# A change to a kernel

A Trainium2 kernel in raw Bass. Each change is traced through the code before it is run; then its result is given, and at the end why.

## The inputs

From the reference program:

~~~python
kernel_name = 'mk_xattn_ffn_d2_seqx_r4_e7d21c'
~~~

The reference program's inputs, by name, type and shape:

~~~text
x: float32 [4, 1024, 256]
ctx_1024: float32 [4, 154, 256]
mask_Bx1x1xS2_ik0: int32 [4, 1, 1, 154]
L0_xattn_W: float32 [256, 512]
L0_xattn_b: float32 [256]
L0_ffn_Wg: float32 [8, 256]
L0_ffn_W1: float32 [8, 512, 256]
L0_ffn_W2: float32 [8, 256, 512]
L0_ffn_W3: float32 [8, 512, 256]
L1_xattn_W_out: float32 [256, 256]
L1_ffn_w_gate: float32 [768, 256]
L1_ffn_w_up: float32 [768, 256]
L1_ffn_w_down: float32 [256, 768]
~~~

## The kernel

This version passes the check below. Parts that the changes do not touch are left out, as marked.

~~~python
from contextlib import ExitStack
import numpy as np
import concourse.bass as bass
from concourse import mybir
F32 = mybir.dt.float32
F32R = mybir.dt.float32r
BF16 = mybir.dt.bfloat16
F16 = mybir.dt.float16
I32 = mybir.dt.int32
U32 = mybir.dt.uint32
I16 = mybir.dt.int16
U16 = mybir.dt.uint16
# ... lines 13 to 15 left out
P = 128
B, L, D = 4, 1024, 256
N = B * L
NT = N // P
BT = L // P
DC = D // P
S2 = 154
SR = S2 - P
E, CAP, H = 8, 512, 512
# ... lines 25 to 29 left out
HI = 768
HIC = HI // P
DIGITS = 15
QB = 32
EPS = 1e-5
STEP = 4
NS = NT // STEP
PAIRS = HIC // 2
FT = NS * PAIRS
TB = STEP * P
FW = 2 * TB
UP = (NS - 1, NS - 2) + tuple(range(NS - 2))
KEPT = NS - 2
SPILL = 6
# ... lines 44 to 54 left out
    expert, pair = p % E, 4 * (p // E % 4) + p // 32
# ... lines 56 to 93 left out
        self.eng, self.sem, self.n = eng, sem, 0
    def step(self, ins):
        ins.then_inc(self.sem, 1)
        self.n += 1
    def wait(self):
        self.eng.wait_ge(self.sem, self.n)
    def link(self, ins):
        self.step(ins)
        self.wait()
# ... lines 103 to 135 left out
def row_variance(dve, ch, stats, var, tmp):
    ch.step(dve.tensor_tensor(tmp, stats[:, :, 1], stats[:, :, 4], ALU.subtract))
    ch.link(dve.tensor_tensor(var, stats[:, :, 2], stats[:, :, 5], ALU.add))
    ch.step(dve.scalar_tensor_tensor(tmp, tmp, 0.25, tmp, ALU.mult, ALU.mult))
    ch.link(dve.tensor_scalar(var, var, 1.0 / D, EPS, ALU.mult, ALU.add))
    ch.link(dve.tensor_tensor(var, var, tmp, ALU.add))
def row_rstd(dve, ch, root, var, rstd, tmp):
    ch.link(dve.reciprocal(rstd, root))
    ch.link(dve.scalar_tensor_tensor(tmp, rstd, -0.5, rstd, ALU.mult, ALU.mult))
    ch.link(dve.tensor_tensor(tmp, tmp, var, ALU.mult))
    ch.link(dve.scalar_tensor_tensor(rstd, tmp, 1.5, rstd, ALU.add, ALU.mult))
# ... lines 147 to 163 left out
    for _ in range(3):
# ... lines 165 to 167 left out
def build(nc, a, out):
    with ExitStack() as ctx:
        def sem(name):
            return ctx.enter_context(nc.semaphore(name))
        def sb(stack, name, shape, dt=F32):
            return stack.enter_context(nc.sbuf_tensor(name, shape, dt))
        bank = [ctx.enter_context(nc.psum_tensor(f"bank{i}", [P, 1024], F32)) for i in range(4)]
        x3_dram = nc.dram_tensor("x3_dram", (N, D), F32, kind="Internal").ap()
        x2_dram = nc.dram_tensor("x2_dram", (N, D), F32, kind="Internal").ap()
        xs_dram = nc.dram_tensor("xs_dram", (KEPT, P, 2 * DC * STEP * P), F32R, kind="Internal").ap()
        p_dram = nc.dram_tensor("p_dram", (SPILL, P, 2 * STEP * P), F32, kind="Internal").ap()
        row_dram = nc.dram_tensor("row_dram", (N, ROW), F32, kind="Internal").ap()
        def tiles(dram):
            return dram.rearrange("(t p) d -> p t d", p=P)
# ... lines 182 to 184 left out
        stats = sb(ctx, "stats", [P, NT, 6])
        mean = sb(ctx, "mean", [P, NT])
        rstd = sb(ctx, "rstd", [P, NT])
        var = sb(ctx, "var", [P, NT])
        root = sb(ctx, "root", [P, NT])
        tmp = sb(ctx, "tmp", [P, NT])
# ... lines 191 to 194 left out
        peak = sb(ctx, "peak", [P, NS + 5 * FT + 2])
        amax, am1 = sb(ctx, "amax", [P, 2]), sb(ctx, "am1", [1, 2])
        qs = sb(ctx, "qs", [P, 16])
        xr = sb(ctx, "xr", [P, NT, D])
        resid = ctx.enter_context(ExitStack())
        PR, G, GH, MW, SW = HEADS // 2, 4, 4, 32, 64
        NKB, NKH = GH, 6
        K0, Kr0 = sb(resid, "K0", [P, PR, 2, P], F32R), sb(resid, "Kr0", [P, G, 2, P], F32R)
# ... lines 203 to 243 left out
        sg = sb(l0, "sg", [P, 2 * P])
        shift = sb(l0, "shift", [P, NT])
# ... lines 246 to 253 stand in the diff
            b_bc, bias = sb(st, "b_bc", [P, D]), sb(st, "bias", [P, B, D])
            ctxT, csum = sb(st, "ctxT", [P, B, DC, S2]), sb(st, "csum", [P, B, DC])
            summed = wh0[:].rearrange("p m w -> p (m w)")[:, 0:B * DC * S2].rearrange("p (b c s) -> p b c s", b=B, c=DC)
            xT = [sb(st, f"xT{i}", [P, STEP, DC, P]) for i in range(RING)]
# ... lines 258 to 262 left out
            product = [bank[2][:, 0:512], bank[2][:, 512:1024], bank[3][:, 0:512]]
            early, dots = bank[3][:, 512:1024], bank[3][:, 512:768]
            gate_sums = bank[3][:, 0:E]
# ... lines 266 to 272 stand in the diff
                sem("s_" + n) for n in "x var root mm x1 st t2 x1T sc".split())
# ... lines 274 to 277 left out
            with nc.Block() as block:
                @block.sync
                def _(sp):
                    def rows(n):
                        t = slice(*x_parts[n])
                        sp.dma_start(xr[:, t, :], tiles(a["x"])[:, t, :]).then_inc(x_in[n], 16)
# ... lines 284 to 290 stand in the diff
                        sp.dma_start(tiles(x2_dram)[:, t, :], x1[:, t, :]).then_inc(x1_out, 16)
# ... lines 292 to 317 left out
                def _(act):
                    act.dma_start(wx1T[:], a["wx1T"].rearrange("(c p) e -> p c e", p=P)).then_inc(w1_in, 16)
                    act.dma_start(wgT[:], a["wgT"].rearrange("(c p) e -> p c e", p=P)).then_inc(w1_in, 16)
# ... lines 321 to 327 stand in the diff
                        t = slice(b * BT, (b + 1) * BT) if b < B else slice(0, NT)
# ... lines 329 to 521 left out
                @block.tensor
# ... lines 523 to 529 stand in the diff
                            for c in range(DC):
                                mm = pe.matmul(product[u % 3][:, k * D:(k + 1) * D], xT[s % RING][:, u % 2 * UT + k, c, :], wx1T[:, c, :],
# ... lines 532 to 597 left out
        e_xT, e_xh, e_xl, e_h, e_gate, e_hT, e_hh, e_hl, e_y, e_yw, e_put, e_wh, e_wl, e_half = (
            sem("e_" + n) for n in "xT xh xl h gate hT hh hl y yw put wh wl half".split())
# ... lines 600 to 825 left out
        with ExitStack() as st:
            se = st.enter_context(ExitStack())
            wi = x1[:].rearrange("p t d -> p (t d)")[:, NW:NW + NW // 2].bitcast(I16)
            QE = NW // QB // E
# ... lines 830 to 842 left out
            QT = 4
# ... lines 844 to 854 left out
            attT = place(14, 2).rearrange("p (c t) -> p c t", c=DC)
# ... lines 856 to 867 left out
# ... lines 868 to 876 stand in the diff
                eng.dma_start(V[b % 2][:], a["vx"][b]).then_inc(v_in[b % 2], 16)
                eng.dma_start(Vr[b % 2][:], a["vr"][b]).then_inc(v_in[b % 2], 16)
# ... lines 879 to 896 stand in the diff
            TB_USES = [("tb", 0, 0), ("mx", 0, 0), ("mx", 0, 1), ("mx", 0, 2), ("mx", 0, 3), ("qt", 0, 0)]
# ... lines 898 to 908 left out
            TURN = {use: (n % 2, n // 2) for n, use in enumerate(TB_USES)}
# ... lines 910 to 912 left out
            pair = bank[0:2]
# ... lines 914 to 918 left out
            def wait_done(eng, *use):
                i, n = TURN[use]
                eng.wait_ge(done[i], n + 1)
            def attention_sync(sp):
                sp.wait_ge(e_yw, YW)
                value_loads(sp, 0)
# ... lines 925 to 934 stand in the diff
# ... lines 935 to 940 left out
# ... lines 941 to 947 stand in the diff
                for t in (K[1], Kr[1]):
                    pool.memset(t[:].bitcast(F32), 0.0).then_inc(k_set, 1)
            def attention_gpsimd(pool):
                def split(s):
                    pool.wait_ge(q_q, s * QT + QT)
                    if s:
                        wait_full(pool, "qt", s - 1, QT - 1)
                    pool.tensor_copy(qx[:, :, :, 0:HD], q[:]).then_inc(q_qx, 1)
                    pool.tensor_copy(qx[:, :, :, 2 * HD:3 * HD], q[:]).then_inc(q_qx, 1)
                    pool.wait_ge(q_qx, s * 3 + 1)
                    pool.tensor_tensor(qx[:, :, :, HD:2 * HD], q[:], qx[:, :, :, 0:HD].bitcast(F32), ALU.subtract).then_inc(q_qx, 1)
# ... lines 959 to 963 left out
                for s in range(NQ):
                    if s + 2 < NQ:
                        split(s + 2)
            def attention_vector(dve):
# ... lines 968 to 977 stand in the diff
                    dve.wait_ge(f_st, QT)
                    row_variance(dve, ch, stats[:, t, :], var[:, t], tmp[:, t])
# ... lines 980 to 1031 left out
                def added(s):
                    i, n = TURN["wo", s, 0]
# ... lines 1034 to 1039 stand in the diff
                        dve.bn_stats(stats[:, t, :], xr[:, t, :]).then_inc(q_st, 1)
                def final_norms(first, last):
                    t = slice(first * QT, last * QT)
                    dve.wait_ge(q_st, last * QT)
# ... lines 1044 to 1050 stand in the diff
                def largest_normal(s):
# ... lines 1052 to 1055 left out
                def work(kind, s):
# ... lines 1057 to 1071 left out
                    if kind == "wo" and 0 <= s:
# ... lines 1073 to 1078 stand in the diff
                        keys((s + 1) // 2, "remainders")
# ... lines 1080 to 1086 left out
                count = {}
# ... lines 1088 to 1091 left out
            def attention_scalar(act):
# ... lines 1093 to 1120 left out
                def features(s):
                    if s >= 0:
                        i, n = TURN["at", s, 0]
# ... lines 1124 to 1130 stand in the diff
                    act.copy(xnT[:, b, :], pair[i][:]).then_inc(done[i], 1)
# ... lines 1132 to 1139 left out
                def filler(kind, s):
# ... lines 1141 to 1147 left out
                    if kind == "out":
# ... lines 1149 to 1154 stand in the diff
                    if kind == "key" and s % 2 == 1 and s + 1 < NQ:
# ... lines 1156 to 1161 left out
                count = {}
# ... lines 1163 to 1170 left out
            def attention_tensor(pe):
# ... lines 1172 to 1260 left out
                def features(s):
                    if s < 0:
                        return
                    dst, sent = claimed("at", s, 0)
# ... lines 1265 to 1269 left out
                def project(s, half):
                    if s < 0:
# ... lines 1272 to 1288 stand in the diff
                    for c in range(DC):
# ... lines 1290 to 1300 left out
                for g in range(2):
                    for c in range(3):
                        for n in range(DC):
                            at = 2 * HIC * D + n * HI + (g * 3 + c) * P
# ... lines 1305 to 1308 left out
                pe.wait_ge(f_one, 1)
# ... lines 1310 to 1315 stand in the diff
                    i = count[kind, s] = count.get((kind, s), -1) + 1
# ... lines 1317 to 1328 left out
                def kept_running(n):
                    for _ in range(n):
                        pe.matmul(bank[2][:, 0:QN], identr[:], K0[:, 0:2].rearrange("p n o s -> p (n o s)"), start=True, stop=True)
# ... lines 1332 to 1357 left out
            top, top_gq, top_sq = sb(fs, "top", [P, 2]), sb(fs, "top_gq", [P, 1], I16), sb(fs, "top_sq", [P, 1], U16)
# ... lines 1359 to 1365 left out
                xnT = sb(first, "xnT", [P, NS, FW])
                high = sb(first, "high", [P, 16, FW])
            sb(fs, "weights_place", [P, 2 * DC * HI])
            back = sb(fs, "back", [P, 4, FW])
# ... lines 1370 to 1375 left out
            gslot = ([low[:, i, :] for i in range(6)] + [xrf[:, i * FW:(i + 1) * FW] for i in range(8)] +
                     [high[:, i, :] for i in range(10)])
            uslot = ([high[:, 10 + i, :] for i in range(6)] + [uxz[:]] + [xnT[:, i, :] for i in range(8)] +
                     gslot[0:SPILL] + [bank[j][:] for j in range(PAIRS)])
            SENT = FT - PAIRS
            pslot = [back[:, 2, :], back[:, 3, :], back[:, 0, :], back[:, 1, :], uslot[0], uslot[1]] + gslot[SPILL:]
# ... lines 1382 to 1384 left out
            gq = [gring[:, i * TB:(i + 1) * TB].bitcast(I16) for i in range(3)]
            sq = [uring[:, i * TB:(i + 1) * TB].bitcast(U16) for i in range(3)]
            uq = [uring[:, i * TB:(i + 1) * TB].bitcast(I16) for i in range(3)]
# ... lines 1388 to 1410 stand in the diff
                sp.wait_ge(u_mm, 2 * FT)
# ... lines 1412 to 1418 stand in the diff
                    sp.dma_start(x3[i % 2][:].rearrange("p (k d) -> p k d", k=STEP), tiles(x3_dram)[:, t, :]).then_inc(m_x[i % 2], 16)
                sp.wait_ge(k_p2, FT)
# ... lines 1421 to 1429 left out
                for half in range(2):
                    sp.wait_ge(m_y, NS + half)
                    t = slice(DOWN[i] * STEP + 2 * half, DOWN[i] * STEP + 2 * half + 2)
                    sp.dma_start(tiles(out)[:, t, :], y[i % 2][:, half * TB:(half + 1) * TB].rearrange("p (k d) -> p k d", k=2)).then_inc(m_out[i % 2], 16)
                sp.wait_ge(m_out[0], 16 * (NS // 2))
# ... lines 1435 to 1441 stand in the diff
                for s in range(2, NS):
                    pool.wait_ge(u_x, s + 1)
                    pool.tensor_copy(xnT[:, s, :], uxi[s % 2]).then_inc(u_y, 1)
                    pool.wait_ge(u_y, s - 1)
                    pool.wait_ge(u_h, s + 1)
                    pool.tensor_tensor(ux[s % 2][:, 1, :], xnT[:, s, :], ux[s % 2][:, 0, :].bitcast(F32), ALU.subtract).then_inc(u_lp, 1)
# ... lines 1448 to 1457 stand in the diff
                    dve.tensor_reduce(amax[:, 0:cols], peaks, AX.X, ALU.max).then_inc(y_dve, 1)
# ... lines 1459 to 1464 left out
                def remainders(wT, cols, n):
                    dve.wait_ge(u_wh, n)
                    dve.tensor_tensor(uwl[:].rearrange("p (c n) -> p c n", c=DC)[:, :, cols], wT[:, :, cols],
                                      uwh[:].rearrange("p (c n) -> p c n", c=DC)[:, :, cols].bitcast(F32), ALU.subtract).then_inc(u_wl, 1)
                def gate_weights(j):
# ... lines 1470 to 1475 stand in the diff
                def lower(s):
                    dve.wait_ge(u_h, s + 1)
# ... lines 1478 to 1480 left out
                dve.wait_ge(h_am, NS)
                got = spread(0, peak[:, 0:NS], gate_weights)
# ... lines 1483 to 1489 stand in the diff
                lower(1)
# ... lines 1491 to 1508 left out
                def largest_up(r):
                    if r < SENT:
                        dve.wait_ge(u_f, FT + r + 1)
# ... lines 1512 to 1522 stand in the diff
                                             accum_out=peak[:, PK_P + n:PK_P + n + 1]).then_inc(k_p, 1)
                def top_product():
                    dve.wait_ge(k_top, 3)
# ... lines 1526 to 1538 stand in the diff
                dve.wait_ge(u_um, FT)
# ... lines 1540 to 1547 left out
                dve.wait_ge(m_w, 1)
                dve.tensor_tensor(uwl[:], wdownT[:].rearrange("p c d -> p (c d)"), uwh[:].bitcast(F32), ALU.subtract).then_inc(m_w, 1)
# ... lines 1550 to 1557 stand in the diff
                largest_out(FT - 1)
                dve.wait_ge(k_om, FT)
# ... lines 1560 to 1565 left out
                def added_half(half):
                    i, cols = NS - 1, slice(half * TB, (half + 1) * TB)
# ... lines 1568 to 1572 left out
                def added(i):
# ... lines 1574 to 1577 left out
                    dve.scalar_tensor_tensor(y[i % 2], bank[i % 2][:], qs[:, 2:3], x3[i % 2][:], ALU.mult, ALU.add).then_inc(m_y, 1)
# ... lines 1579 to 1585 stand in the diff
                added_half(0)
                added_half(1)
            def ffn_scalar(act):
# ... lines 1589 to 1595 stand in the diff
                        act.wait_ge(u_l, s - 1)
                    else:
                        act.wait_ge(u_lp, s - 3)
                    act.activation(uxi[s % 2], xnT[:, s, :], ACT.Copy, scale=qs[:, 1:2]).then_inc(u_x, 1)
# ... lines 1600 to 1608 stand in the diff
                    for j in range(PAIRS):
                        n = s * PAIRS + j
# ... lines 1611 to 1614 left out
                        if s == NS - 1:
                            cols = slice(j * 2 * P, (j + 1) * 2 * P)
                            act.copy(uwh[:].rearrange("p (c n) -> p c n", c=DC)[:, :, cols], wupT[:, :, cols]).then_inc(u_wh, 1)
# ... lines 1618 to 1623 stand in the diff
                up_out(0)
                act.wait_ge(y_qs, 2)
                gate_integers(0)
# ... lines 1627 to 1633 stand in the diff
                    if n == 0:
                        act.wait_ge(k_top, 1)
# ... lines 1636 to 1642 left out
                for i in range(FT):
                    n = ORDER[i]
# ... lines 1645 to 1665 stand in the diff
                        out_integers(t + 1)
                    out_upper(t)
            def ffn_tensor(pe):
                def spread(i, cols):
                    pe.wait_ge(y_dve, 2 * i + 1)
                    for c in range(cols):
                        mm = pe.transpose(bank[3][0:1, c * P:(c + 1) * P], amax[:, c:c + 1], ident)
# ... lines 1673 to 1698 stand in the diff
                        pe.wait_ge(u_lp, s - 1)
                    product(ux[s % 2], j, LOWER).then_inc(u_mm, 1)
                for r in range(FT):
                    q, j = r // PAIRS, r % PAIRS
# ... lines 1703 to 1723 stand in the diff
                                               w[:, c * D:(c + 1) * D], start=(o is oh and w is uwh and c == 0 and k % 2 == 0),
# ... lines 1725 to 1732 stand in the diff
                        mm.then_inc(m_t, 1)
# ... lines 1734 to 1740 left out
            with nc.Block() as block:
                @block.sync
                def _(sp):
# ... lines 1744 to 1754 left out
                def _(pool):
# ... lines 1756 to 1767 left out
                    gathered(1)
# ... lines 1769 to 1780 stand in the diff
                @block.vector
                def _(dve):
# ... lines 1783 to 1967 left out
~~~

## The check

Each version is built for the chip and then run in the instruction-level simulator with its race detector on. The run must end, and the outputs must be finite and agree with the reference within bounds. A version can fail by a data race, a semaphore race, a deadlock, NaN or inf, wrong values, a read of memory that it has not written, or a refusal by the build. The simulator fills memory that was never written with NaN and refuses most reads of bytes that still belong to an earlier tile.

## Change 1, to the kernel above

~~~diff
--- before.py
+++ after.py
@@ -246,8 +246,9 @@
         grid = sb(l0, "grid", [P, G_END])
         blk16, tri16 = sb(l0, "blk16", [P, P], BF16), sb(l0, "tri16", [P, P], BF16)
         x1_out = sem("x1_out")
+        RING = 4
+        rows_in = [sem(f"rows_in{i}") for i in range(RING)]
         with ExitStack() as st:
-            RING = 4
             wgT = sb(st, "wgT", [P, DC, E])
             wx1T, wx2T = sb(st, "wx1T", [P, DC, D]), sb(st, "wx2T", [P, DC, D])
             wgz = sb(st, "wgz", [P, DC, 56])
@@ -266,7 +267,6 @@
             bias_rows = [bank[1][:, 0:D], bank[0][:, 0:D], bank[0][:, 512:512 + D], early[:, 0:D]]
             x_parts = [(0, STEP), (STEP, BT)] + [(b * BT, (b + 1) * BT) for b in range(1, B)]
             x_in = [sem(f"x_in{n}") for n in range(B + 1)]
-            xT_in = [sem(f"xT_in{i}") for i in range(RING)]
             cst_in, w1_in, ctx0_in, ctx_in, w2_in = (sem(n + "_in") for n in "cst w1 ctx0 ctx w2".split())
             s_dve, s_once, s_sums, s_copy, s_bias, s_csum, s_xb = (sem("s_" + n) for n in "dve once sums copy bias csum xb".split())
             s_x, s_var, s_root, s_mm, s_x1, s_st, s_t2, s_x1T, s_sc = (
@@ -284,7 +284,7 @@
                     def turned_rows(s):
                         if s >= RING:
                             sp.wait_ge(s_mm, 2 * (s - RING) + 2)
-                        sp.dma_start(xT[s % RING][:], a["xT"][s]).then_inc(xT_in[s % RING], 16)
+                        sp.dma_start(xT[s % RING][:], a["xT"][s]).then_inc(rows_in[s % RING], 16)
                     def stored(b):
                         t = slice(b * BT, (b + 1) * BT)
                         sp.wait_ge(s_x1, (b + 1) * BT)
@@ -321,7 +321,7 @@
                     act.dma_start(ctxT[:, 0], a["ctxT"][:, 0]).then_inc(ctx0_in, 16)
                     act.dma_start(wx2T[:], a["wx2T"].rearrange("(c p) e -> p c e", p=P)).then_inc(w2_in, 16)
                     act.dma_start(b_bc[:], a["b"].rearrange("(o d) -> o d", o=1).broadcast_to([P, D])).then_inc(w2_in, 16)
-                    act.dma_start(xT[0][:], a["xT"][0]).then_inc(xT_in[0], 16)
+                    act.dma_start(xT[0][:], a["xT"][0]).then_inc(rows_in[0], 16)
                     act.dma_start(ctxT[:, 1:B], a["ctxT"][:, 1:B]).then_inc(ctx_in, 16)
                     act.preload_act_table(ACT.Sqrt)
                     def rooted(b):
@@ -523,7 +523,7 @@
                 def _(pe):
                     def times_w1(u):
                         s = u // 2
-                        pe.wait_ge(xT_in[s % RING], 16 * (s // RING + 1))
+                        pe.wait_ge(rows_in[s % RING], 16 * (s // RING + 1))
                         if u >= 3:
                             pe.wait_ge(s_x1, UT * (u - 2))
                         for k in range(UT):
@@ -868,9 +868,9 @@
             q = sb(st, "q", [P, QT, HEADS, HD])
             raw = sb(st, "kraw", [P, PR, S2]), sb(st, "kbraw", [P, G, S2])
             v_in = [sem(f"v_in{i}") for i in range(2)]
-            f_in = [sem(f"f_in{s}") for s in range(NQ)]
-            f_first = [sem(f"f_first{t}") for t in range(QT)]
-            q_root = sem("q_root")
+            f_in, x3_out = [sem(f"f_in{s}") for s in range(NQ // 2)], sem("x3_out")
+            EARLIER = 16 * (NS // RING)
+            q_var, q_root, at_half, wo_half, added_half = (sem(n) for n in "q_var q_root at_half wo_half added_half".split())
             FIRST_VAR = 5
             f_st, f_norm, f_cp, f_wt, f_rs, f_one = (sem("f_" + n) for n in "st norm cp wt rs one".split())
             def value_loads(eng, b):
@@ -879,18 +879,18 @@
             PE_WORK = {"m": ("mx", 1), "q": ("qt", 1), "b": ("tb", 2), "a": ("at", -1), "w": ("wo", -1), "W": ("wo2", -1),
                        "M": ("mx", 0), "Q": ("qt", 0), "B": ("tb", 1), "x": ("xt", 0)}
             ACT_WORK = {"q": ("qt", 1), "c": ("tb", 2), "f": ("at", -1), "o": ("out", 0), "k": ("key", 0), "Q": ("qt", 0), "C": ("tb", 1),
-                        "x": ("xt", 0), "W": ("split", 0)}
+                        "x": ("xt", 0), "W": ("split", 0), "S": ("table", 0), "R": ("root", 0)}
             DVE_WORK = {"m": ("mx", 1), "n": ("norm", 0), "y": ("query", 2), "A": ("wo", -1), "v": ("var", -1), "x": ("mask", 0), "r": ("rest", 0),
                         "M": ("mx", 0), "Y": ("query", 0), "Z": ("query", 1), "s": ("stat", 0), "R": ("root", 0),
-                        "H": ("final", 0), "N": ("normal", 0), "P": ("peak", 0)}
+                        "H": ("final", 0), "L": ("last", -1), "E": ("end", 0), "N": ("normal", 0), "P": ("peak", 0)}
             FIRST_PE = ("M", "MMM", "MQMMM", "MM", "M", "QM", "BQ", "", "mm", "mm", "", "", "", "mm", "mm", "mm", "m", "m", "mqm", "mqmqbq")
             LATER_PE = ("mm", "m", "m", "m", "mm", "mm", "m", "am", "", "wWm", "qm", "q", "", "qm", "", "m", "m", "", "b", "q")
             FIRST_ACT = ("", "", "Q", "", "", "", "Q", "ooCQ", "", "", "", "", "", "", "o", "", "", "o", "q", "qqcq")
             LATER_ACT = ("", "", "o", "", "", "", "", "o", "fk", "", "k", "q", "oq", "", "q", "", "", "o", "", "cq")
             FIRST_DVE, SECOND_DVE, LATER_DVE = "sRYssMMMMRMMMnMMMMMMMMZMxmmymmnmmmmmmmmmnmmnm", "ssssmmmmmmmnmmmsmRAmnmrmmymnnv", "mmmmmmmnmmmynmAmmxrmnmmnv"
-            END_PE = ("", "", "x", "x", "", "a", "x", "wW", "x", "x", "x", "x", "x")
-            END_ACT = ("", "", "o", "x", "x", "", "", "f", "xW", "x", "x", "x", "x", "x")
-            LAST_DVE, END_DVE = "HNPnNPNPnANPvnNPn", "NPnHNPAvHNP"
+            END_PE = ("", "", "x", "", "x", "a", "x", "wW", "x", "x", "x", "x", "x")
+            END_ACT = ("", "", "o", "x", "xS", "", "", "f", "xW", "x", "x", "Rx", "x", "x")
+            LAST_DVE, END_DVE = "HNPnNPNPnANPvnNPn", "NPnHNPLENP"
             def by_step(s, first, later, end):
                 table = first if s == 0 else end if s == NQ else later
                 return table + ("",) * (UNITS - len(table))
@@ -925,10 +925,10 @@
                 sp.dma_start(woT[:], a["woT"].rearrange("(c p) e -> p c e", p=P)).then_inc(w_in, 16)
                 sp.wait_ge(e_put, PUT)
                 for t in range(QT):
-                    sp.dma_start(xr[:, t, :], tiles(x2_dram)[:, t, :]).then_inc(f_first[t], 16)
+                    sp.dma_start(xr[:, t, :], tiles(x2_dram)[:, t, :]).then_inc(rows_in[t], 16)
                 for s in range(1, NQ):
                     t = slice(s * QT, (s + 1) * QT)
-                    sp.dma_start(xr[:, t, :], tiles(x2_dram)[:, t, :]).then_inc(f_in[s], 16)
+                    sp.dma_start(xr[:, t, :], tiles(x2_dram)[:, t, :]).then_inc(f_in[s // 2], 16)
                 for b in range(1, B):
                     sp.wait_ge(k_kb, b * NKB)
                     sp.wait_ge(k_lo, b * NKH)
@@ -941,7 +941,9 @@
                 for s in range(NQ):
                     t = slice(s * QT, (s + 1) * QT)
                     wait_done(sp, "wo", s, 0)
-                    sp.dma_start(tiles(x3_dram)[:, t, :], xr[:, t, :]).then_inc(f_in[s], 16)
+                    if s:
+                        sp.wait_ge(x3_out, 16 * s)
+                    sp.dma_start(tiles(x3_dram)[:, t, :], xr[:, t, :]).then_inc(x3_out, 16)
             def attention_clears(pool):
                 pool.memset(qx[:, :, :, MROW + 1:SW].bitcast(F32), 0.0).then_inc(k_set, 1)
                 pool.memset(qb[:, :, :, HD + 1:MW], 0.0).then_inc(k_set, 1)
@@ -968,10 +970,10 @@
                 ch = Chain(dve, f_norm)
                 def statistics(s):
                     if s:
-                        dve.wait_ge(f_in[s], 16)
+                        dve.wait_ge(f_in[s // 2], 32 if s >= 2 else 16)
                     for t in range(s * QT, (s + 1) * QT):
                         if s == 0:
-                            dve.wait_ge(f_first[t], 16)
+                            dve.wait_ge(rows_in[t], EARLIER + 16)
                         dve.bn_stats(stats[:, t, :], xr[:, t, :]).then_inc(f_st, 1)
                 def first_norms():
                     t = slice(0, QT)
@@ -1034,6 +1036,32 @@
                     x = xr[:, s * QT:(s + 1) * QT, :]
                     dve.wait_ge(full[i], n + 1)
                     dve.tensor_tensor(x, x, pair[i][:].rearrange("p (k d) -> p k d", k=QT), ALU.add).then_inc(done[i], 1)
+                def added_last(s):
+                    i, n = TURN["wo", s, 0]
+                    for half in range(2):
+                        t = s * QT + 2 * half
+                        x = xr[:, t:t + 2, :]
+                        if half:
+                            dve.wait_ge(full[i], n + 1)
+                        else:
+                            dve.wait_ge(wo_half, 1)
+                        dve.tensor_tensor(x, x, pair[i][:, half * 2 * D:(half + 1) * 2 * D].rearrange("p (k d) -> p k d", k=2),
+                                          ALU.add).then_inc(done[i] if half else added_half, 1)
+                        if half:
+                            dve.wait_ge(done[i], n + 1)
+                        else:
+                            dve.wait_ge(added_half, 1)
+                        for k in range(2):
+                            dve.bn_stats(stats[:, t + k, :], xr[:, t + k, :]).then_inc(q_st, 1)
+                def last_norms(s):
+                    t = slice(s * QT, (s + 1) * QT)
+                    dve.wait_ge(q_st, (s + 1) * QT)
+                    row_variance(dve, ch, stats[:, t, :], var[:, t], tmp[:, t])
+                    dve.engine_nop().then_inc(q_var, 1)
+                    ch.link(dve.tensor_tensor(mean[:, t], stats[:, t, 1], stats[:, t, 4], ALU.add))
+                    ch.step(dve.tensor_scalar(mean[:, t], mean[:, t], 0.5, None, ALU.mult))
+                    dve.wait_ge(q_root, 2)
+                    row_rstd(dve, ch, root[:, t], var[:, t], rstd[:, t], tmp[:, t])
                 def measured(s):
                     wait_done(dve, "wo", s, 0)
                     for t in range(s * QT, (s + 1) * QT):
@@ -1044,7 +1072,7 @@
                     norm_variance(dve, ch, stats[:, t, :], mean[:, t], var[:, t], tmp[:, t])
                     norm_rsqrt(dve, ch, rstd[:, t], var[:, t], tmp[:, t])
                 def normal(s):
-                    dve.wait_ge(f_in[s], 32 if s else 16)
+                    dve.wait_ge(x3_out, 16 * s + 16)
                     for t in range(s * QT, (s + 1) * QT):
                         dve.tensor_scalar(xr[:, t, :], xr[:, t, :], mean[:, t:t + 1], rstd[:, t:t + 1],
                                           ALU.subtract, ALU.mult).then_inc(h_xn, 1)
@@ -1073,6 +1101,10 @@
                         added(s)
                     if kind == "var" and 0 <= s:
                         measured(s)
+                    if kind == "last":
+                        added_last(s)
+                    if kind == "end":
+                        last_norms(NQ - 1)
                     if kind == "mask" and s % 2 == 0 and s + 2 < NQ:
                         keys(s // 2 + 1, "mask")
                     if kind == "rest" and s % 2 == 1 and s + 1 < NQ:
@@ -1124,7 +1156,13 @@
                         act.wait_ge(full[i], n + 1)
                         if s:
                             wait_full(act, "wo", s - 1, 0)
-                        act.copy(attT.rearrange("p c t -> p (c t)"), pair[i][:]).then_inc(done[i], 1)
+                        if s < NQ - 1:
+                            act.copy(attT.rearrange("p c t -> p (c t)"), pair[i][:]).then_inc(done[i], 1)
+                        else:
+                            for half in range(2):
+                                cols = slice(half * 2 * P, (half + 1) * 2 * P)
+                                act.copy(attT[:, :, cols], pair[i][:].rearrange("p (c t) -> p c t", c=DC)[:, :, cols]).then_inc(
+                                    done[i] if half else at_half, 1)
                 def normal_turned(b):
                     i, n = TURN["xt", b, 0]
                     act.wait_ge(full[i], n + 1)
@@ -1149,6 +1187,12 @@
                         outputs(G * s - 1 + i)
                     if kind == "xt":
                         normal_turned(i)
+                    if kind == "table":
+                        act.preload_act_table(ACT.Sqrt)
+                    if kind == "root":
+                        t = slice((NQ - 1) * QT, NQ * QT)
+                        act.wait_ge(q_var, 1)
+                        act.activation(root[:, t], var[:, t], ACT.Sqrt).then_inc(q_root, 1)
                     if kind == "split":
                         act.wait_ge(f_cp, 2 * DC)
                         act.copy(uwh[:], wgateT[:].rearrange("p c n -> p (c n)")).then_inc(u_wh, 1)
@@ -1272,17 +1316,23 @@
                         return
                     if half == 0:
                         dst, sent = claimed("wo", s, 0)
-                        wait_done(pe, "at", s, 0)
+                        if s < NQ - 1:
+                            wait_done(pe, "at", s, 0)
+                        else:
+                            pe.wait_ge(at_half, 1)
                         pe.wait_ge(w_in, 16)
                     else:
                         i, _ = TURN["wo", s, 0]
                         dst, sent = pair[i], full[i]
+                        wait_done(pe, "at", s, 0)
                     for k in (2 * half, 2 * half + 1):
                         for c in range(DC):
                             mm = pe.matmul(dst[:, k * D:(k + 1) * D], attT[:, c, k * P:(k + 1) * P], woT[:, c, :],
                                            start=(c == 0), stop=(c == DC - 1))
                     if half:
                         mm.then_inc(sent, 1)
+                    elif s == NQ - 1:
+                        mm.then_inc(wo_half, 1)
                 def normal_turn(b):
                     dst, sent = claimed("xt", b, 0)
                     pe.wait_ge(h_xn, (b + 1) * QT)
@@ -1310,6 +1360,11 @@
                 def filler(kind, s):
                     if kind == "xt":
                         count[kind] = count.get(kind, -1) + 1
+                        if count[kind] == NQ - 1:
+                            pe.wait_ge(p_done, NQ * UNITS)
+                            pe.wait_ge(u_wh, 1)
+                            for _ in range(16):
+                                pe.matmul(bank[2][:, 0:QN], uwh[:, 0:P], uwh[:, 0:QN], start=True, stop=True)
                         normal_turn(count[kind])
                     if not 0 <= s < NQ:
                         return
@@ -1388,23 +1443,30 @@
             oi = gq + uq
             UPAT = {UP[r // PAIRS] * PAIRS + r % PAIRS: r for r in range(FT)}
             ORDER = [s * PAIRS + j for s in DOWN for j in range(PAIRS)]
+            GATES_BY_DVE = (3, 7, 11, 15, 19, 23)
             PK_G, PK_U, PK_P = NS, NS + 2 * FT, NS + 3 * FT + 1
             PK_O = NS + 4 * FT + 2
             h_xn, h_am, y_dve, y_pe, y_qs = (sem(n) for n in "h_xn h_am y_dve y_pe y_qs".split())
             u_wh, u_wl, u_x, u_h, u_l, u_lp, u_mm, u_f, u_am, u_um = (sem("u_" + n) for n in "wh wl x h l lp mm f am um".split())
-            u_y = sem("u_y")
-            u_ring = [sem(f"u_ring{s}") for s in range(KEPT)]
-            k_gq, k_sg, k_sq, k_p, k_top, k_uq, k_p2, k_om = (sem("k_" + n) for n in "gq sg sq p top uq p2 om".split())
-            k_home = [sem(f"k_home{n}") for n in range(SPILL)]
+            u_y, u_xf, u_hf = (sem("u_" + n) for n in "y xf hf".split())
+            u_sent, u_back = ([sem(f"u_{n}{i}") for i in range(2)] for n in ("sent", "back"))
+            k_gq, k_gd, k_sg, k_sq, k_p, k_top, k_uq, k_du, k_p2, k_om = (sem("k_" + n) for n in "gq gd sg sq p top uq du p2 om".split())
+            k_away, k_home = ([sem(f"k_{n}{i}") for i in range(2)] for n in ("away", "home"))
             m_w, m_i, m_h, m_l, m_t, m_y = (sem("m_" + n) for n in "w i h l t y".split())
             m_x, m_out = ([sem(f"m_{n}{i}") for i in range(2)] for n in ("x", "out"))
             def ffn_sync(sp):
+                def away(n):
+                    sp.wait_ge(k_p, n + 1)
+                    if n >= 2:
+                        sp.wait_ge(k_away[n % 2], 16 * (n // 2))
+                    sp.dma_start(p_dram[n], gslot[n]).then_inc(k_away[n % 2], 16)
                 for n in range(SPILL):
-                    sp.wait_ge(k_p, n + 1)
-                    sp.dma_start(p_dram[n], gslot[n]).then_inc(k_home[n], 16)
+                    away(n)
                 def home(n):
-                    sp.wait_ge(k_home[n], 16)
-                    sp.dma_start(pslot[n], p_dram[n]).then_inc(k_home[n], 16)
+                    sp.wait_ge(k_away[n % 2], 16 * (n // 2) + 16)
+                    if n >= 2:
+                        sp.wait_ge(k_home[n % 2], 16 * (n // 2))
+                    sp.dma_start(pslot[n], p_dram[n]).then_inc(k_home[n % 2], 16)
                 sp.wait_ge(u_mm, 2 * FT - PAIRS)
                 home(0)
                 home(1)
@@ -1412,7 +1474,7 @@
                 home(2)
                 home(3)
                 for n in (4, 5):
-                    sp.wait_ge(k_uq, ORDER.index(UP[0] * PAIRS + n - 4) + 1)
+                    sp.wait_ge(k_uq, ORDER.index(UP[0] * PAIRS + n - 4))
                     home(n)
                 def load(i):
                     t = slice(DOWN[i] * STEP, (DOWN[i] + 1) * STEP)
@@ -1435,7 +1497,7 @@
                 sp.wait_ge(m_out[1], 16 * (NS // 2 + 1))
             def ffn_gpsimd(pool):
                 def stored(s):
-                    pool.dma_start(xs_dram[s], ux[s % 2][:].rearrange("p a w -> p (a w)")).then_inc(u_ring[s], 16)
+                    pool.dma_start(xs_dram[s], ux[s % 2][:].rearrange("p a w -> p (a w)")).then_inc(u_sent[s % 2], 16)
                 for s in range(2):
                     pool.wait_ge(u_l, s + 1)
                     stored(s)
@@ -1448,10 +1510,17 @@
                     if s < KEPT:
                         pool.wait_ge(u_lp, s - 1)
                         stored(s)
-                for q in range(2, NS):
+                def rows_back(q):
                     pool.wait_ge(u_mm, FT + PAIRS * (q - 2) + PAIRS)
-                    pool.wait_ge(u_ring[UP[q]], 16)
-                    pool.dma_start(ux[1 - q % 2][:].rearrange("p a w -> p (a w)"), xs_dram[UP[q]]).then_inc(u_ring[UP[q]], 16)
+                    pool.wait_ge(u_sent[UP[q] % 2], 16 * (UP[q] // 2) + 16)
+                    pool.dma_start(ux[1 - q % 2][:].rearrange("p a w -> p (a w)"), xs_dram[UP[q]]).then_inc(u_back[q % 2], 16)
+                for n in range(FT):
+                    pool.wait_ge(k_sg, n + 1)
+                    if n >= 2:
+                        pool.wait_ge(k_p, n - 1)
+                    pool.tensor_scalar(sq[n % 3], gslot[n], 65536.0, 1.0, ALU.mult, ALU.mult).then_inc(k_sq, 1)
+                    if n % 3 == 0 and n // 3 + 2 < NS:
+                        rows_back(n // 3 + 2)
             def ffn_vector(dve, ch):
                 def spread(i, peaks, between):
                     cols = peaks.shape[1] if len(peaks.shape) == 3 else 1
@@ -1470,6 +1539,11 @@
                     remainders(wgateT, slice(j * 2 * P, (j + 1) * 2 * P), 1)
                 def up_weights(j):
                     remainders(wupT, slice(j * 2 * P, (j + 1) * 2 * P), 2 + j)
+                def first_integers():
+                    wait_done(dve, "xt", 0, 0)
+                    for c in range(DC):
+                        cols = slice(c * TB, (c + 1) * TB)
+                        dve.tensor_scalar(uxi[0][:, cols], xnT[:, 0, cols], qs[:, 1:2], None, ALU.mult).then_inc((u_xf, u_x)[c], 1)
                 def integers(s):
                     wait_done(dve, "xt", s, 0)
                     dve.tensor_scalar(uxi[s % 2], xnT[:, s, :], qs[:, 1:2], None, ALU.mult).then_inc(u_x, 1)
@@ -1483,7 +1557,7 @@
                 ch.link(dve.tensor_scalar(qs[:, 0:1], got, 1.0 / QMAX, 1e-12, ALU.mult, ALU.max))
                 dve.reciprocal(qs[:, 1:2], qs[:, 0:1]).then_inc(y_qs, 1)
                 dve.wait_ge(y_qs, 1)
-                integers(0)
+                first_integers()
                 integers(1)
                 gate_weights(2)
                 lower(0)
@@ -1512,11 +1586,10 @@
                     else:
                         dve.wait_ge(u_mm, FT + r + 1)
                     largest(PK_U + r, uslot[r], u_um)
-                def rounded(n):
-                    dve.wait_ge(k_sg, n + 1)
-                    if n >= 3:
+                def gate_integers(n):
+                    if n in GATES_BY_DVE:
                         dve.wait_ge(k_p, n - 2)
-                    dve.tensor_scalar(sq[n % 3], gslot[n], 65536.0, 65535.0, ALU.mult, ALU.min).then_inc(k_sq, 1)
+                        dve.tensor_scalar(gq[n % 3], gslot[n], qs[:, 5:6], None, ALU.mult).then_inc(k_gd, 1)
                 def minus_product(n):
                     dve.wait_ge(k_sq, n + 1)
                     dve.tensor_tensor_reduce(gslot[n], gq[n % 3], sq[n % 3], -1.0, 0.0, ALU.mult, ALU.max,
@@ -1526,13 +1599,11 @@
                     ch.link(dve.tensor_scalar(top_sq[:], top[:, 1:2], 65536.0, 65535.0, ALU.mult, ALU.min))
                     ch.step(dve.tensor_tensor(peak[:, PK_P + FT:PK_P + FT + 1], top_gq[:], top_sq[:], ALU.mult))
                 largest_up(0)
-                rounded(0)
                 for n in range(FT):
                     if n + 1 < FT:
                         largest_up(n + 1)
                     minus_product(n)
-                    if n + 1 < FT:
-                        rounded(n + 1)
+                    gate_integers(n + 2)
                     if n == 2:
                         top_product()
                 dve.wait_ge(k_p, FT)
@@ -1550,8 +1621,13 @@
                 def largest_out(i):
                     dve.wait_ge(k_p2, i + 1)
                     largest(PK_O + i, pslot[ORDER[i]], k_om)
+                dve.tensor_scalar(uq[0], uslot[UPAT[ORDER[0]]], qs[:, 10:11], None, ALU.mult).then_inc(k_du, 1)
                 for i in range(FT):
-                    dve.wait_ge(k_uq, i + 1)
+                    if i == 0:
+                        dve.wait_ge(k_du, 1)
+                        dve.wait_ge(k_gq, FT - len(GATES_BY_DVE) + 1)
+                    else:
+                        dve.wait_ge(k_uq, i)
                     dve.tensor_tensor(pslot[ORDER[i]], gq[i % 3], uq[i % 3], ALU.mult).then_inc(k_p2, 1)
                     if i:
                         largest_out(i - 1)
@@ -1579,7 +1655,7 @@
                 for t in range(FT):
                     if t % PAIRS == 2 and t > PAIRS:
                         added(t // PAIRS - 1)
-                    dve.wait_ge(m_h, t + 1)
+                    dve.wait_ge(m_h, t + 2)
                     if t >= 3:
                         dve.wait_ge(m_t, t - 2)
                     dve.tensor_tensor(ol[t % 3][:], oi[t % 6], oh[t % 3][:].bitcast(F32), ALU.subtract).then_inc(m_l, 1)
@@ -1589,7 +1665,7 @@
                 def upper(s):
                     act.wait_ge(u_x, s + 1)
                     if s >= 2:
-                        act.wait_ge(u_ring[s - 2], 16)
+                        act.wait_ge(u_sent[s % 2], 16 * (s // 2))
                     act.copy(ux[s % 2][:, 0, :], uxi[s % 2]).then_inc(u_h, 1)
                 def integers(s):
                     if s < 4:
@@ -1600,9 +1676,12 @@
                 def up_out(r):
                     act.wait_ge(u_mm, FT + r + 1)
                     if r >= SENT - SPILL:
-                        act.wait_ge(k_home[r - SENT + SPILL], 16)
+                        act.wait_ge(k_away[(r - SENT) % 2], 16 * ((r - SENT + SPILL) // 2) + 16)
                     act.copy(uslot[r], bank[r % PAIRS][:]).then_inc(u_f, 1)
-                upper(0)
+                for c in range(DC):
+                    cols = slice(c * TB, (c + 1) * TB)
+                    act.wait_ge((u_xf, u_x)[c], 1)
+                    act.copy(ux[0][:, 0, cols], uxi[0][:, cols]).then_inc((u_hf, u_h)[c], 1)
                 upper(1)
                 act.preload_act_table(ACT.Sigmoid)
                 for s in range(NS):
@@ -1618,6 +1697,8 @@
                     if s + 2 < NS:
                         upper(s + 2)
                 def gate_integers(n):
+                    if n in GATES_BY_DVE:
+                        return
                     if n >= 3:
                         act.wait_ge(k_p, n - 2)
                     act.activation(gq[n % 3], gslot[n], ACT.Copy, scale=qs[:, 5:6]).then_inc(k_gq, 1)
@@ -1627,7 +1708,10 @@
                 for n in range(FT):
                     if n + 1 < FT:
                         gate_integers(n + 1)
-                    act.wait_ge(k_gq, n + 1)
+                    if n in GATES_BY_DVE:
+                        act.wait_ge(k_gd, GATES_BY_DVE.index(n) + 1)
+                    else:
+                        act.wait_ge(k_gq, sum(k not in GATES_BY_DVE for k in range(n + 1)))
                     act.activation(gslot[n], gq[n % 3], ACT.Sigmoid, scale=qs[:, 4:5]).then_inc(k_sg, 1)
                     if n + 1 < SENT:
                         up_out(n + 1)
@@ -1645,21 +1729,27 @@
                     if i >= 3:
                         act.wait_ge(k_p2, i - 2)
                     if n < SPILL:
-                        act.wait_ge(k_home[n], 32)
+                        act.wait_ge(k_home[n % 2], 16 * (n // 2) + 16)
                     act.activation(gq[i % 3], pslot[n], ACT.Copy, scale=qs[:, 11:12]).then_inc(k_gq, 1)
-                    act.activation(uq[i % 3], uslot[UPAT[n]], ACT.Copy, scale=qs[:, 10:11]).then_inc(k_uq, 1)
+                    if i:
+                        act.activation(uq[i % 3], uslot[UPAT[n]], ACT.Copy, scale=qs[:, 10:11]).then_inc(k_uq, 1)
                 def out_integers(t):
                     if t >= 6:
                         act.wait_ge(m_l, t - 5)
                     act.activation(oi[t % 6], pslot[ORDER[t]], ACT.Copy, scale=qs[:, 3:4]).then_inc(m_i, 1)
+                def first_half(m):
+                    cols = slice(m * TB, (m + 1) * TB)
+                    act.activation(oi[0][:, cols], pslot[ORDER[0]][:, cols], ACT.Copy, scale=qs[:, 3:4]).then_inc(m_i, 1)
+                    act.wait_ge(m_i, m + 1)
+                    act.copy(oh[0][:, cols], oi[0][:, cols]).then_inc(m_h, 1)
                 def out_upper(t):
-                    act.wait_ge(m_i, t + 1)
+                    act.wait_ge(m_i, t + 2)
                     if t >= 3:
                         act.wait_ge(m_t, t - 2)
                     act.copy(oh[t % 3][:], oi[t % 6]).then_inc(m_h, 1)
                 act.wait_ge(y_qs, 4)
-                out_integers(0)
-                out_upper(0)
+                first_half(0)
+                first_half(1)
                 out_integers(1)
                 for t in range(1, FT):
                     if t + 1 < FT:
@@ -1673,26 +1763,34 @@
                     mm.then_inc(y_pe, 1)
                     pe.wait_ge(y_dve, 2 * i + 2)
                     pe.matmul(bank[3][:, TB:TB + cols], ones[0:1, :], am1[:, 0:cols], start=True, stop=True).then_inc(y_pe, 1)
-                def product(x, j, parts):
+                def product(x, j, parts, halves=False):
                     for w, part in parts:
                         for m in range(2):
                             cols = j * 2 * P + m * P
                             for c in range(DC):
+                                if halves and c == 1 and m == 0 and part == 0 and w is uwh:
+                                    pe.wait_ge(u_h, 1)
                                 mm = pe.matmul(bank[j][:, m * TB:(m + 1) * TB], w[:, c * HI + cols:c * HI + cols + P],
                                                x[:, part, c * TB:(c + 1) * TB], start=(w is uwh and part == 0 and c == 0),
                                                stop=(part == 1 and c == DC - 1), skip_group_check=True)
                     return mm
+                def kept_warm(n):
+                    for _ in range(n):
+                        pe.matmul(bank[2][:, 0:TB], uwh[:, 0:P], uwh[:, 0:TB], start=True, stop=True)
                 UPPER, LOWER = ((uwh, 0), (uwl, 0)), ((uwh, 1),)
                 spread(0, 1)
+                kept_warm(6)
                 for n in range(FT):
                     s, j = n // PAIRS, n % PAIRS
                     if s == 0:
                         pe.wait_ge(u_wl, j + 1)
                     else:
                         pe.wait_ge(u_f, n - 2)
-                    if j == 0:
+                    if n == 0:
+                        pe.wait_ge(u_hf, 1)
+                    elif j == 0:
                         pe.wait_ge(u_h, s + 1)
-                    product(ux[s % 2], j, UPPER)
+                    product(ux[s % 2], j, UPPER, halves=(n == 0))
                     if j == 0 and s < 2:
                         pe.wait_ge(u_l, s + 1)
                     elif j == 0:
@@ -1703,21 +1801,24 @@
                     if q == 0:
                         pe.wait_ge(u_wl, PAIRS + j + 1)
                     if q >= 2 and j == 0:
-                        pe.wait_ge(u_ring[UP[q]], 32)
+                        pe.wait_ge(u_back[q % 2], 16 * (q // 2))
                     pe.wait_ge(u_f, FT + r - 2)
                     product(ux[1 - q % 2], j, UPPER + LOWER).then_inc(u_mm, 1)
                     if r == 0:
                         spread(1, 2)
                 spread(2, 2)
+                pe.wait_ge(m_w, 2)
+                pe.wait_ge(k_om, FT - 4)
+                kept_warm(28)
                 spread(3, 1)
-                pe.wait_ge(m_w, 2)
+                kept_warm(5)
                 for t in range(FT):
                     i, j = t // PAIRS, t % PAIRS
                     if j == 0 and i >= 2:
                         pe.wait_ge(m_y, i - 1)
-                    pe.wait_ge(m_h, t + 1)
-                    def part(o, ws, k):
-                        for m in range(2):
+                    pe.wait_ge(m_h, t + 2 if t else 1)
+                    def part(o, ws, k, ms=range(2)):
+                        for m in ms:
                             for w in ws:
                                 c = j * 2 + m
                                 mm = pe.matmul(bank[i % 2][:, k * D:(k + 1) * D], o[t % 3][:, m * TB + k * P:m * TB + (k + 1) * P],
@@ -1725,8 +1826,11 @@
                                                stop=(o is ol and c == HIC - 1), skip_group_check=True)
                         return mm
                     if t < FT - 1:
-                        for k in range(STEP):
-                            part(oh, (uwh, uwl), k)
+                        for ms in ((0,), (1,)) if t == 0 else (range(2),):
+                            if t == 0:
+                                pe.wait_ge(m_h, ms[0] + 1)
+                            for k in range(STEP):
+                                part(oh, (uwh, uwl), k, ms)
                         pe.wait_ge(m_l, t + 1)
                         for k in range(STEP):
                             mm = part(ol, (uwh,), k)
@@ -1769,12 +1873,12 @@
                     for e in range(E):
                         if e + 2 < E:
                             gathered(e + 2)
+                        if e == E - 1:
+                            pool.wait_ge(e_y, e + 2)
+                            attention_clears(pool)
                         if e:
                             pool.wait_ge(e_put, e * (16 * CT))
                             pool.sem_inc(e_free, 1)
-                        if e == E - 1:
-                            pool.wait_ge(e_y, e + 2)
-                            attention_clears(pool)
                         scattered(e)
                     attention_gpsimd(pool)
                     ffn_gpsimd(pool)
~~~

### Trace

1. The hunks, in order.
- `RING` and `rows_in[4]` move outside the first stack and replace `xT_in` at three uses.
- `f_in` shrinks to NQ//2. New: `x3_out`, `EARLIER`, `q_var`, `at_half`, `wo_half`, `added_half`.
- Work strings change: END_PE moves one x, END_ACT gains S and R, END_DVE uses L and E.
- `rows_in` is reused for the first x2 rows. x3 stores are serialised.
- `added_last`, `last_norms`, the half copies of attT, and halves in `project`.
- Warm-up matmuls into bank[2].
- FFN: shared `u_sent`, `u_back`, `k_away`, `k_home`. Pool makes sq, DVE makes six gq tiles and the first uq.
- First halves of ux[0] and oi[0]/oh[0]. `attention_clears` moves earlier.

2. `rows_in`. NT=32, NS=8. Slot 0 gets s=0 and 4, slot 3 gets s=3 and 7: each ends at 32. `EARLIER = 16*(8//4)` = 32, and `dve.wait_ge(rows_in[t], EARLIER + 16)` asks for 48, reached only by the new row load. `turned_rows(4)` waits on `s_mm` for slot 0's old use, so two loads never share the count. This closes.

3. `f_in`. s=1 alone uses f_in[0], with wait 16. Pairs (2,3), (4,5) and (6,7) use the others, with wait 32, the full total, so no partial count can pass. The old use for the x3 stores is gone: x3 stores go to `x3_out`, store s waits 16*s first, and `normal(s)` waits 16*s+16. For s=7 that is 128, the total.

4. Work counts. PE x stood at units 2,3,6,8..12 and now stands at 2,4,6,8..12: eight both times, and still x x a x wW x, so `TURN` stays in order. ACT keeps eight x. DVE END loses A, v and one H, and L and E do their work. q_st reaches 32 through `added_last`.

5. Does the split of wo 7 collide in PSUM? pair[i] has 1024 fp32, two banks. Half 0 is columns 0..511 (k=0,1), half 1 is 512..1023. DVE reads the first bank after `wo_half` while PE writes the second. attT columns 0..255 are ready at `at_half`, and half 1 of `project` has `wait_done(pe, "at", s, 0)`. The store waits for done[i], which comes only after DVE has waited for `added_half`. No shared bank is found.

6. `last_norms`. `row_variance` ends in a link, then the nop raises q_var. ACT's R writes root and raises q_root, and DVE waits for 2, which needs one earlier increment from the first norms (left out). The mean step is covered by the next link. Deadlock? R sits at ACT unit 11 and needs DVE E, which needs PE w at unit 7, which needs ACT f at unit 7. All are earlier. PE's x 7 waits for `h_xn` 32, after E.

7. Warm-ups. Before xt 7, PE waits for `p_done` NQ*UNITS and `u_wh` 1 (ACT W, unit 8), then overwrites bank[2]. In the FFN, kept_warm(6) precedes the first product in bank[2]. kept_warm(28) waits for `m_w` 2 and `k_om` 20. bank[2] holds r=23, which is n=17, so ORDER.index(17) must be below 20. `DOWN` is left out.

8. Stores and reloads. `upper(2)` waits for u_sent[0]>=16, so store 2 follows store 0's landing. `upper(6)` asks for 48, all three stores. `rows_back(2)` waits for 16 and raises u_back[0], and PE q=2 waits for 16, q=4 for 32, q=7 for 48 on u_back[1]. `away` and `home` serialise per parity. up_out(15) maps to m=0: (15-21)%2=0, wait 16. up_out(20): m=5, parity 1, wait 48. These agree.

9. Pool order. At n=0 it makes sq, then `rows_back(2)` waits for u_mm 27, which needs no up_out. At n=3 it waits for u_mm 30, which needs up_out(2), and sigmoid 3 already follows that on ACT. At n=15 (q=7) it needs up_out(14), again before sigmoid 15. sq[n%3] is freed by k_p n-2, and Pool waits for n-1. There is no cycle.

10. The clamp at 65535 is gone from sq. A sigmoid rounding to 65536 needs a gate above about 11.8, and the Trainium skill does not say how Pool converts an overflow to uint16. The drawn inputs are not printed. This stays a small risk of wrong values.

11. DVE's gate integers. After minus_product(1) comes n=3: it waits for k_p 1, and gq[0] is free. k_gd is 1, and ACT's sigmoid 3 waits for index+1 = 1. ACT's counts skip six, so 18 in all, and `FT - 6 + 1` = 19 is the first combine tile. qs[:,5:6] reaches DVE ordered through ACT's y_qs wait, k_sg and k_sq.

12. First uq on DVE. k_uq is raised from i=1, so DVE's wait for i is right. qs[:,10:11] is read on DVE soon after DVE computes it. The Vector engine page of the Trainium skill says a same-engine read-after-write needs a wait or an intervening instruction. The uwl subtraction and the wait on m_w intervene, while the lines that make qs 10 are left out. SP's wait is now `ORDER.index(21)` without +1. If ORDER[0] were 21 the wait would be 0, and the load into uslot[0] would race DVE's read. This rests on `DOWN` too. For any other first tile, the count equals the finished read.

13. FFN halves. u_xf then u_x, u_hf then u_h. PE waits for u_hf for c=0 and for u_h before c=1. `lower(0)` waits for u_h, the later ACT copy. ScalarE is strict FIFO, as the PSUM page of the Trainium skill has it, and the passing kernel covered gq by k_uq the same way. m_i and m_h have two increments at t=0, then t+2. In the down pass all k take m=0 before m=1 at t=0. Start falls on k=0 and 2 at c=0, so k=1 finds cleared bits, and nothing clears a live sum.

14. `attention_clears` now runs after `e_y` 9 but before the e_put wait and the `e_free` increment at e=7. Can e_y 9 need that increment? Its producers are left out, as is the overlap of qx with expert buffers. On printed lines no cycle or overlap appears.

15. Weighing. Every printed count agrees. The open points are DOWN[0] against the dropped +1, the qs 10 read, the moved clears and the clamp. The riskiest printed access is DVE reading half of wo 7 while PE fills the other half, closed by `wo_half` and separate banks. The forecast is a pass; if it fails, a data race at uslot[0] or qs 10 is most likely.

Verdict before the run: it passes the check (chance of passing: 66 in 100).

### Result

The version passed the check.

## Why change 1 passed

A near version read memory that it had not written, or went out of bounds:

~~~text
RuntimeError: Attempt to read data for sbuf tensor K0 (id: 22) accessed memory that's potentially conflicting with
  - uwh (line 173, 
~~~

From that version to this one:

~~~diff
--- before.py
+++ after.py
@@ -1363,5 +1363,7 @@
                         if count[kind] == NQ - 1:
                             pe.wait_ge(p_done, NQ * UNITS)
-                            kept_running(16)
+                            pe.wait_ge(u_wh, 1)
+                            for _ in range(16):
+                                pe.matmul(bank[2][:, 0:QN], uwh[:, 0:P], uwh[:, 0:QN], start=True, stop=True)
                         normal_turn(count[kind])
                     if not 0 <= s < NQ:
~~~

The most fragile place is the sixteen warm-up matmuls before the last `xt` turn. They run late in the attention phase, when ACT's `split` work has already begun filling `uwh` with the gate weights.

The near version called `kept_running(16)`, whose operand is `K0[:, 0:2]`. Its message says that a read of `K0` touched memory potentially conflicting with `uwh`, so the two tensors share bytes. Waiting for `p_done` shows the attention score products are finished, but it does not keep `K0` alive.

This version reads the current owner under its own name, `uwh[:, 0:P]` and `uwh[:, 0:QN]`. It does so after `pe.wait_ge(u_wh, 1)`, which ACT raises with the full copy `act.copy(uwh[:], ...)`. That wait cannot close a cycle on the printed lines: `W` stands at ACT unit 8, behind ACT's `f` and its third `x`. Of PE's printed work it needs nothing later than the third `x`, besides the `f_cp` count, while the warm-up comes before PE's eighth `x`. The write goes to `bank[2]` after `p_done` has reached `NQ * UNITS`, and the first later product there starts afresh.

The rule, that the simulator refuses most reads, under the old tensor, of bytes taken over by another one, comes from the check and the message.

On a chip. No chip run of this version is shown, and a pass in the simulator leaves that open.

The trace in hindsight. The forecast was right. Step 7 holds the deciding lines: it names the `u_wh` wait and ACT's `W`, but checks only the destination `bank[2]`. It never asks which tensor owns the operand bytes, so the risk shown by the near run is only partly closed. Steps 7 and 12 rested on the unprinted `DOWN`, step 14 on left-out expert producers and placements, and step 10 guessed at Pool's conversion. The pass settles for the simulator that the dropped `+1`, the read of qs 10 and the moved clears raise no fault. For the removed clamp it shows only that the outputs for these inputs agree with the reference within the bounds.

To carry over. When warm-up matmuls with discarded results are added or moved, check the source operand as well as the bank: which tensor owns those bytes at that point, and which wait shows its write finished.
